# A change to a kernel

A Trainium2 kernel in raw Bass. Each change is traced through the code before it is run; then its result is given, and at the end why.

## The inputs

From the reference program:

~~~python
kernel_name = 'mk_vit_tower_cls_d1_tok_img768_r4_3d304e'
~~~

The reference program's inputs, by name, type and shape:

~~~text
x: float32 [128, 224, 224, 3]
cls_tok: float32 [1, 1, 192]
L0_tok_W: float32 [3840, 192]
L0_tok_b: float32 [192]
L0_attn_Wq: float32 [192, 192]
L0_attn_Wk: float32 [192, 192]
L0_attn_Wv: float32 [192, 192]
L0_attn_Wo: float32 [192, 192]
L0_attn_anchor_w: float32 [6, 32, 6]
L0_attn_anchors: float32 [6, 6]
L0_attn_lam: float32 [6]
L0_ffn_weight_t: int8 [192, 192]
L0_ffn_bias: float32 [192]
~~~

## The kernel

This version passes the check below. Parts that the changes do not touch are left out, as marked.

~~~python
from contextlib import ExitStack
import concourse.bass as bass
from concourse import mybir
F32 = mybir.dt.float32
F32R = mybir.dt.float32r
BF16 = mybir.dt.bfloat16
I8 = mybir.dt.int8
ALU = mybir.AluOpType
ACT = mybir.ActivationFunctionType
AX_X = mybir.AxisListType.X
B, IMG, CH = 128, 224, 3
PT = 16
G = IMG // PT
HR = PT // 2
D = 192
H, HD = 6, 32
HG = H // 2
NTOK = G * G + 1
TP = NTOK + 1
TC = TP // 2
DC = D // 2
DA = 128
DB = D - DA
BIAS_LO = 96
NF = HR * PT
OW = HG * (HD + 1)
EA = 6
QR = PT // 4
TH = 16
MID, TOP, BOTTOM = range(3)
LN_EPS = 1e-5
SCALE = HD ** -0.5
ACT_INV = 50.0
EFF = 0.02 * 0.01
MAGIC = 12582912.0
# ... lines 36 to 41 stand in the diff
    def plus(self, j):
        return At(self.k, self.r + j, self.mod)
    @property
    def fixed(self):
        return isinstance(self.k, int)
    @property
    def n(self):
        return self.k * self.mod + self.r
    @property
    def slot(self):
        return self.r % self.mod
    def within(self, count):
        return not self.fixed or 0 <= self.n < count
    def reuses(self, slots):
        return not self.fixed or self.n >= slots
    def count(self, per, more):
        return self.k * (self.mod * per) + (self.r * per + more)
    def landed(self, per):
        return (self.k + (self.r // self.mod + 1)) * per
    def before(self, per):
        return (self.k + self.r // self.mod) * per
def vit_block(nc, x, cls_tok, tok_w, tok_b, wq, wk, wv, wo, anchor_w, anchors, lam, ffn_w, ffn_b, out):
    h_dram = nc.dram_tensor("h_scratch", (B, TP, D), F32).ap()
    xn_dram = nc.dram_tensor("xn_scratch", (B, TP, D), F32).ap()
    x_rows = x.rearrange("(g b) (t q r) w c -> t q b g (r w c)", b=32, q=4, r=QR)
    with ExitStack() as ctx:
        def sb(name, shape, dt=F32, where=ctx):
            return where.enter_context(nc.sbuf_tensor(name, shape, dt))
        def sem(name):
            return ctx.enter_context(nc.semaphore(name))
        banks = [ctx.enter_context(nc.psum_tensor(f"bank{i}", [128, 512], F32)) for i in range(6)]
        o_bank = ctx.enter_context(nc.psum_tensor("o_bank", [128, 2, 512], F32))
        ident = sb("ident", [128, 128])
        wa_hi = sb("wa_hi", [DA, 3, D], F32R)
        wa_lo = sb("wa_lo", [DA, 3, D], F32R)
        wb = sb("wb", [2 * DB, 3, D], F32R)
        wb_rest = sb("wb_rest", [BIAS_LO + 1, 3, D], F32R)
        wo_hi = sb("wo_hi", [DC, 2, D], F32R)
        wo_lo = sb("wo_lo", [DC, 2, D], F32R)
        ffn_w_bf = sb("ffn_w_bf", [DC, 2, D], BF16)
        ffn_bias = sb("ffn_bias", [TC, D])
        minus_half = sb("minus_half", [128, 16])
        h_t = sb("h_t", [B, 2, G + 1, D])
        xn_t = sb("xn_t", [B, G + 1, D])
        stats = sb("stats", [B, 2, G + 1, 6])
        ln = sb("ln", [B, 2, 8, G + 1])
# ... lines 88 to 91 left out
def norm_factors(nc, link, st, v, half):
    link(nc.gpsimd.tensor_tensor(v[0], st[:, :, 1], st[:, :, 4], ALU.add))
    link(nc.gpsimd.tensor_tensor(v[1], st[:, :, 1], st[:, :, 4], ALU.subtract))
    link(nc.gpsimd.tensor_tensor(v[2], st[:, :, 2], st[:, :, 5], ALU.add))
    link(nc.gpsimd.tensor_tensor(v[3], v[1], v[1], ALU.mult))
    link(nc.gpsimd.tensor_scalar(v[4], v[2], 1.0 / D, LN_EPS, ALU.mult, ALU.add))
    link(nc.gpsimd.tensor_scalar(v[5], v[3], 0.25, 0.0, ALU.mult, ALU.add))
    link(nc.gpsimd.tensor_tensor(v[4], v[4], v[5], ALU.add))
    link(nc.gpsimd.tensor_tensor(v[6], v[4], half, ALU.pow))
    link(nc.gpsimd.tensor_scalar(v[7], v[0], -0.5, 0.0, ALU.mult, ALU.add))
def build_tokens(nc, s):
    (ctx, tokens, sb, sem, banks, ident, wa_hi, wa_lo, wb, wb_rest, wo_hi, wo_lo, ffn_w_bf, ffn_bias, minus_half,
     h_dram, xn_dram, x_rows) = (
        s[n] for n in ("ctx", "tokens", "sb", "sem", "banks", "ident", "wa_hi", "wa_lo", "wb", "wb_rest", "wo_hi",
                       "wo_lo", "ffn_w_bf", "ffn_bias", "minus_half", "h_dram", "xn_dram", "x_rows"))
# ... lines 107 to 115 stand in the diff
    pads_stored = sem("pads_stored")
    zeroed = sem("zeroed")
    zeros_made = sem("zeros_made")
    ident_made = sem("ident_made")
    masks_made = sem("masks_made")
    crops_made = sem("crops_made")
    bottom_made = sem("bottom_made")
    crops_copied = sem("crops_copied")
    w_high = sem("w_high")
# ... lines 125 to 302 stand in the diff
    stats_made = sem("stats_made")
# ... lines 304 to 311 stand in the diff
        with eng.Fori(1, G // 2 - 1) as k:
            for r in range(2):
                step(At(k, r, 2))
        for t in range(G - 2, G):
# ... lines 316 to 335 stand in the diff
                for j in range(G):
                    p = j % 2
# ... lines 338 to 352 stand in the diff
                    dve.wait_ge(embedded, t.count(G, j - 1))
                pix = x_t[:, t.slot, :, :].rearrange("p g (r c s u) -> p c s g r u", r=QR, s=3, u=TH)[:, j]
                for c in range(3):
# ... lines 356 to 361 stand in the diff
                dve.wait_ge(embedded, t.count(G, j + 1))
                nc.vector.tensor_tensor(h_t[:, t.slot, j, :], token_bank(j % 2)[:, 0:D], tok_bias[:],
                                        ALU.add).then_inc(h_made, 1)
# ... lines 365 to 400 stand in the diff
                def link(ins):
                    at[0] += 1
                    ins.then_inc(ln_step, 1)
                    pool.wait_ge(ln_step, t.count(LN_PER, at[0]))
                    pool.sem_inc(passed, 1)
                norm_factors(nc, link, st, v, minus_half[:, 0:T])
                if not first:
# ... lines 408 to 430 stand in the diff
        s[n] for n in ("ctx", "attention", "sb", "sem", "banks", "ident", "wa_hi", "wa_lo", "wb", "wb_rest", "wo_hi",
                       "wo_lo", "ffn_w_bf", "ffn_bias", "minus_half", "h_dram", "xn_dram", "out"))
    h_t, xn_t, stats, ln, o_bank = (s[n] for n in ("h_t", "xn_t", "stats", "ln", "o_bank"))
    NS = 3
    ST = 3 * HD
    HP = H // 2
    TW = 64
    OR = TW + HD + 1
# ... lines 439 to 467 left out
    S_BANK, T_BANK, MISC = banks[0:2], banks[2], banks[3:6]
    def wide(bank, parts):
        return bank[0:parts, 0:2 * TP].rearrange("p (a n) -> p a n", a=2)
    def rows(bank):
        return bank[0:TC, 0:2 * D].rearrange("p (a n) -> p a n", a=2)
# ... lines 473 to 479 left out
    last_row_xn = sem("last_row_xn")
    last_row_stored = sem("last_row_stored")
# ... lines 482 to 493 left out
    LAST = (G - 1) % 2
    def images(eng, step):
        first, last = 3 * NS, B - 2 - NS
# ... lines 497 to 504 left out
    with nc.Block() as block:
        @block.sync
        def _(sp):
            def stack(n, dst, row, src):
                sp.dma_start(dst[row * HD:(row + 1) * HD, n.slot, :, :].bitcast(F32), src[:, n.slot, :, :].bitcast(F32))\
                    .then_inc(stacked[n.slot], 16)
# ... lines 511 to 516 left out
            def step(i):
# ... lines 518 to 522 left out
                if b.within(B):
                    if b.reuses(NS):
                        sp.wait_ge(h1_done, b.count(1, 1 - NS))
                    sp.dma_start(h_in[:, b.slot, :, :], h_dram[b.n].rearrange("(c p) d -> p c d", p=TC))\
                        .then_inc(h_landed[b.slot], 16)
                if d.within(B):
                    sp.wait_ge(qhi_done, d.count(1, 1))
                    stack(d, q_st, 0, q_hi)
                    stack(d, q_st, 1, q_hi)
                    sp.wait_ge(qlo_done, d.count(1, 1))
                    stack(d, q_st, 2, q_lo)
                    sp.wait_ge(khi_done, d.count(1, 1))
                    stack(d, k_st, 0, k_hi)
                    stack(d, k_st, 2, k_hi)
                    sp.wait_ge(klo_done, d.count(1, 1))
                    stack(d, k_st, 1, k_lo)
                if a.within(B):
                    sp.wait_ge(mrow_done, a.count(1, 1))
                    sp.dma_start(q_st[ST:ST + 2, a.slot, :, :].bitcast(F32), max_rows[:, a.slot, :].bitcast(F32)).then_inc(max_landed[a.slot], 16)
                if k.within(B):
                    sp.wait_ge(y_done, k.count(1, 1))
# ... lines 544 to 551 stand in the diff
                sp.wait_ge(y_stored[n % NS], 32 * (n // NS + 1))
        @block.tensor
        def _(pe):
            def turn(bank, src, n, width):
                for ic in range(2):
                    for c in range(2):
                        last = pe.transpose(bank[0:width, ic * TP + c * TC:ic * TP + (c + 1) * TC],
                                            src[:, n.slot, c, ic * width:(ic + 1) * width], ident[0:TC, 0:TC])
                return last
# ... lines 561 to 565 left out
            def project_wide(bank, n, w):
                for g in range(2):
                    pairs = products(n, w, slice(g * DC, (g + 1) * DC), slice(0, TP))
                    for i, (weights, inputs) in enumerate(pairs):
                        last = pe.matmul(bank[0:DC, g * TP:(g + 1) * TP], weights, inputs, start=i == 0,
                                         stop=i == len(pairs) - 1)
                return last
            def project_values(bank, n):
                for c in range(2):
                    pairs = products(n, V, slice(0, D), slice(c * TC, (c + 1) * TC))
                    for i, (weights, inputs) in enumerate(pairs):
                        last = pe.matmul(bank[0:TC, c * D:(c + 1) * D], inputs, weights, start=i == 0,
# ... lines 578 to 797 left out
        def _(dve):
# ... lines 799 to 806 left out
            def step(i):
# ... lines 808 to 858 left out
                if has_a:
# ... lines 860 to 864 left out
                    nc.vector.tensor_copy(max_parts[:, a.slot, :, 0:H], neg_max[:, a.slot, :, :]).then_inc(mpart_done, 1)
                    dve.wait_ge(mpart_done, a.count(2, 1))
                    nc.vector.tensor_tensor(max_parts[:, a.slot, :, H:2 * H], neg_max[:, a.slot, :, :],
                                            max_parts[:, a.slot, :, 0:H].bitcast(F32),
                                            ALU.subtract).then_inc(mpart_done, 1)
                if has_f:
# ... lines 871 to 873 left out
                    for ic, rows_in in enumerate((DA, DB)):
                        last = nc.vector.tensor_tensor(x_lo[0:rows_in, f.slot, ic, :], wide(MISC[2], rows_in)[:, ic, :],
                                                       x_hi[0:rows_in, f.slot, ic, :].bitcast(F32), ALU.subtract)
                    last.then_inc(xlo_done, 1)
                if has_c:
                    dve.wait_ge(ahi_done, c.count(1, 1))
                    if c.reuses(NS):
                        dve.wait_ge(op_done, c.count(1, 1 - NS))
                    low_part(a_lo[:, c.slot, :, :], MISC[0], a_hi[:, c.slot, :, :], alo_done)
                if has_e:
                    dve.wait_ge(h1_done, e.count(1, 1))
                    for cc in range(2):
                        last = nc.vector.bn_stats(st2[:, e.slot, cc, :], h1[:, e.slot, cc, :])
                    last.then_inc(st2_done, 1)
            nc.vector.memset(vals[:], 0.0).then_inc(consts, 1)
# ... lines 889 to 895 stand in the diff
            nc.vector.memset(x_lo[DB:BIAS_LO + 1, :, 1, :].bitcast(F32), 1.0).then_inc(consts, 1)
            images(dve, step)
        @block.gpsimd
        def _(pool):
            def step(i):
                e = i.plus(-2)
                if not e.within(B):
                    return
                pool.wait_ge(st2_done, e.count(1, 1))
                st = st2[:, e.slot, :, :]
                v = [ln2[:, e.slot, j, :] for j in range(9)]
                at = [0]
                def link(ins):
                    at[0] += 1
                    ins.then_inc(ln2_step, 1)
                    pool.wait_ge(ln2_step, e.count(LN2_PER, at[0]))
                    pool.sem_inc(passed, 1)
                norm_factors(nc, link, st, v, minus_half[0:TC, 0:2])
                if e.reuses(NS):
                    pool.wait_ge(qt_done, e.count(1, 1 - NS))
                    pool.sem_inc(passed, 1)
                for cc in range(2):
                    nc.gpsimd.tensor_scalar(qx[:, e.slot, cc, :], h1[:, e.slot, cc, :], v[7][:, cc:cc + 1],
                                            v[6][:, cc:cc + 1], ALU.add, ALU.mult).then_inc(ln2_step, 1)
                if e.reuses(NS):
                    pool.wait_ge(y_done, e.count(1, 1 - NS))
                nc.gpsimd.tensor_tensor(hb[:, e.slot, :, :], h1[:, e.slot, :, :],
                                        ffn_bias[:].unsqueeze(1).broadcast_to([TC, 2, D]), ALU.add).then_inc(hb_done, 1)
            made = [0]
            def link_last(ins):
# ... lines 926 to 933 stand in the diff
_OUTS = [((B, NTOK, D), "float32")]
def kernel(**inputs):
    import numpy as _np
    import concourse.bacc as _bacc
    from concourse import mybir as _mybir
    from concourse.bass_utils import run_bass_kernel_spmd as _run
    nc = _bacc.Bacc("TRN2", target_bir_lowering=False, num_devices=1)
    arrays, args = {}, []
    for name in _INS:
# ... lines 943 to 949 stand in the diff
        args.append(nc.dram_tensor(f"in_{name}_dram", a.shape, _mybir.dt.from_np(a.dtype), kind="ExternalInput").ap())
    for i, (shape, dtype) in enumerate(_OUTS):
        dt = _mybir.dt.from_np(_np.dtype(dtype))
        args.append(nc.dram_tensor(f"out_{i}_dram", shape, dt, kind="ExternalOutput").ap())
    vit_block(nc, *args)
    r = _run(nc, [arrays], core_ids=[0])
    return r.results[0]["out_0_dram"]
~~~

## The check

Each version is built for the chip and then run in the instruction-level simulator with its race detector on. The run must end, and the outputs must be finite and agree with the reference within bounds. A version can fail by a data race, a semaphore race, a deadlock, NaN or inf, wrong values, a read of memory that it has not written, or a refusal by the build. The simulator fills memory that was never written with NaN and refuses most reads of bytes that still belong to an earlier tile.

## Change 1, to the kernel above

~~~diff
--- before.py
+++ after.py
@@ -36,6 +36,8 @@
 GROUPS = 5
 INTERIOR, LEFT, RIGHT = range(3)
 Q, K, V, O = range(4)
+RAW_ORDER = (1, 3, 0, 2, 4)
+EARLY = 10
 class At:
     def __init__(self, k, r, mod):
         self.k, self.r, self.mod = k, r, mod
@@ -107,9 +109,30 @@
     h_t, xn_t, stats, ln = (s[n] for n in ("h_t", "xn_t", "stats", "ln"))
     e_t = sb("e_t", [128, 3, 3, 2, 3, D], F32, tokens)
     x_t = sb("x_t", [128, 2, 4, QR * IMG * CH], F32, tokens)
+    xt = sb("xt", [128, 2, 2, 3, B], F32, tokens)
     tok_bias = sb("tok_bias", [B, D], F32, tokens)
+    w_raw = sb("w_raw", [DA, 3, 2, D], F32, tokens)
+    wo_raw = sb("wo_raw", [DC, 2, D], F32, tokens)
+    ffn_raw = sb("ffn_raw", [DC, 2, D], I8, tokens)
+    an_row = sb("an_row", [DB + 1, H, EA], F32, tokens)
+    lam_row = sb("lam_row", [DB + 1, H], F32, tokens)
+    kb_row = sb("kb_row", [DB + 1, H, HD], F32, tokens)
+    m_right = sb("m_right", [NF, 1], F32, tokens)
+    m_left = sb("m_left", [NF, 1], F32, tokens)
+    assert GROUPS * 6 == 2 * (G + 1)
+    raw = h_t[:].rearrange("p a j d -> p (a j d)").rearrange("p (g m s d) -> p g m s d", g=GROUPS, m=2, s=3)
+    w_of = [raw[:, RAW_ORDER.index(g)] for g in range(GROUPS)]
+    pairs = xn_t[:].rearrange("p j d -> p (j d)")[:, 0:2 * 6 * D].rearrange("p (i m s d) -> p i m s d", i=2, m=2, s=3)
+    left_pair, right_pair = pairs[:, 0], pairs[:, 1]
+    bias = slice(DB, DB + 1)
+    aw_row = xt[bias].rearrange("p a m c b -> p (a m c b)")[:, 0:H * HD * EA].rearrange("p (h d e) -> p h d e", h=H, d=HD)
+    upper, lower = slice(0, 64), slice(64, 128)
+    x_half = [sem(f"x_half{i}") for i in range(2)]
     x_landed = [sem(f"x_landed{i}") for i in range(2)]
-    w_landed = sem("w_landed")
+    left_landed = sem("left_landed")
+    right_landed = sem("right_landed")
+    whole_landed = sem("whole_landed")
+    anchors_landed = sem("anchors_landed")
     small_landed = sem("small_landed")
     biases_landed = sem("biases_landed")
     cls_landed = sem("cls_landed")
@@ -125,178 +148,6 @@
     bias_step = sem("bias_step")
     prep = sem("prep")
     passed = sem("passed")
-    w_turned = sem("w_turned")
-    with ExitStack() as setup:
-        assert GROUPS * 6 == 2 * (G + 1)
-        raw = h_t[:].rearrange("p a j d -> p (a j d)").rearrange("p (g m s d) -> p g m s d", g=GROUPS, m=2, s=3)
-        w_raw = xn_t[0:DC].rearrange("p j d -> p (j d)")[:, 0:8 * (DA + 2 * DB)].rearrange(
-            "p (i a n) -> p i a n", i=4, a=2)
-        ffn_raw = sb("ffn_raw", [DC, 2, D], I8, setup)
-        aw_row = sb("aw_row", [DB + 1, H, HD, EA], F32, setup)
-        an_row = sb("an_row", [DB + 1, H, EA], F32, setup)
-        lam_row = sb("lam_row", [DB + 1, H], F32, setup)
-        kb_row = sb("kb_row", [DB + 1, H, HD], F32, setup)
-        m_right = sb("m_right", [NF, 1], F32, setup)
-        m_left = sb("m_left", [NF, 1], F32, setup)
-        space = x_t[:, 1, :, :].rearrange("p g n -> p (g n)")[:, 0:4 * 6 * D].rearrange("p (j m s d) -> p j m s d", j=4, m=2, s=3)
-        left_pair, right_pair, masked = space[:, 0], space[:, 1], space[:, 2:4]
-        upper, lower = slice(0, 64), slice(64, 128)
-        bias = slice(DB, DB + 1)
-        def crop(row, col, p=slice(0, 128)):
-            return e_t[p, row, col]
-        def by_group(ap):
-            return ap.rearrange("p (j g d) -> p g d j", g=2, d=HD)
-        def grouped(ap):
-            return ap.rearrange("p (g d j) -> p g d j", g=2, d=HD)
-        def weight(i, chunk, dst, p0, p1):
-            src = banks[i][p0:p1, chunk * D:(chunk + 1) * D]
-            dst = dst[p0:p1, i, :]
-            return (src, dst) if i == V else (by_group(src), grouped(dst))
-        with nc.Block() as block:
-            @block.sync
-            def _(sp):
-                def load(dst, src, landed=small_landed):
-                    sp.dma_start(dst, src).then_inc(landed, 16)
-                sp.dma_start(raw.rearrange("p g m s d -> p (g m s d)"), s["tok_w"].rearrange("p g m s d -> p (g m s d)"))\
-                    .then_inc(w_landed, 16)
-                for i, w in enumerate(("wq", "wk", "wv", "wo")):
-                    by_half = s[w].rearrange("(a p) n -> p a n", p=DC)
-                    load(w_raw[:, i, :, 0:D], by_half)
-                    if i != O:
-                        load(w_raw[:, i, :, D:DA + 2 * DB], by_half[:, :, DA:D])
-                load(aw_row[bias], s["anchor_w"].rearrange("h d e -> (h d e)").rearrange("(o n) -> o n", o=1))
-                load(an_row[bias], s["anchors"].rearrange("h e -> (h e)").rearrange("(o n) -> o n", o=1))
-                load(lam_row[bias], s["lam"].rearrange("(o n) -> o n", o=1))
-                load(ffn_raw[:].bitcast(mybir.dt.int32), s["ffn_w"].rearrange("(a p) n -> p a n", p=DC))
-                for q in range(4):
-                    sp.dma_start(x_t[32 * q:32 * q + 32, 0, :, :], x_rows[0, q]).then_inc(x_landed[0], 16)
-                load(tok_bias[:], s["tok_b"].rearrange("(o n) -> o n", o=1).broadcast_to([B, D]), biases_landed)
-                load(ffn_bias[:], s["ffn_b"].rearrange("(o n) -> o n", o=1).broadcast_to([TC, D]), biases_landed)
-                sp.wait_ge(biases_landed, 32)
-            @block.gpsimd
-            def _(pool):
-                pool.memset(ident[:], 0.0).then_inc(zeroed, 1)
-                pool.wait_ge(zeroed, 1)
-                pool.affine_select(out=ident[:], in_=ident[:], compare_op=ALU.not_equal, fill=1.0, base=0,
-                                   pattern=[[-1, 128]], channel_multiplier=1).then_inc(ident_made, 1)
-                pool.memset(minus_half[:], -0.5).then_inc(ident_made, 1)
-                w = [raw[lower, g] for g in range(GROUPS)]
-                full, left, right = (crop(BOTTOM, col, lower) for col in (INTERIOR, LEFT, RIGHT))
-                pool.wait_ge(w_landed, 16)
-                pool.wait_ge(masks_made, 2)
-                nc.gpsimd.tensor_tensor(left, w[0], w[2], ALU.add).then_inc(bottom_made, 1)
-                nc.gpsimd.tensor_tensor(right, w[0], w[4], ALU.add).then_inc(bottom_made, 1)
-                for i, (pair, mask) in enumerate(((w[4], m_left), (w[2], m_right))):
-                    nc.gpsimd.tensor_scalar(masked[lower, i, :, 1, :], pair[:, :, 1, :], mask[lower, 0:1], None,
-                                            ALU.mult).then_inc(bottom_made, 1)
-                pool.wait_ge(bottom_made, 4)
-                nc.gpsimd.tensor_tensor(full, left, w[4], ALU.add).then_inc(bottom_made, 1)
-                pool.wait_ge(bottom_made, 5)
-                for i, side in enumerate((left, right)):
-                    nc.gpsimd.tensor_tensor(side[:, :, 1, :], side[:, :, 1, :], masked[lower, i, :, 1, :], ALU.add)\
-                        .then_inc(bottom_made, 1)
-                pool.wait_ge(small_landed, 16 * (7 + 4))
-                nc.gpsimd.tensor_tensor(aw_row[bias], aw_row[bias],
-                                        an_row[bias].unsqueeze(2).broadcast_to([1, H, HD, EA]), ALU.mult)\
-                    .then_inc(bias_step, 1)
-            @block.tensor
-            def _(pe):
-                pe.wait_ge(ident_made, 2)
-                pe.wait_ge(small_landed, 16 * (7 + 4))
-                for i in range(4):
-                    for ic in range(2):
-                        for oc in range(2):
-                            rows = slice(ic * DA, (ic + 1) * DA) if i != O else slice(ic * DC, (ic + 1) * DC)
-                            last = pe.transpose(banks[i][0:DA if i != O else DC, ic * D + oc * DC:ic * D + (oc + 1) * DC],
-                                                w_raw[:, i, oc, rows], ident[0:DC, 0:DC])
-                last.then_inc(w_turned, 1)
-            @block.scalar
-            def _(act):
-                def high(src, dst, done, **scale):
-                    nc.scalar.activation(dst, src, ACT.Copy, **scale).then_inc(done, 1)
-                def kept(row, p):
-                    full = crop(row, INTERIOR, p)
-                    high(full[:, :, 2, :], crop(row, LEFT, p)[:, :, 2, :], crops_copied)
-                    high(full[:, :, 0, :], crop(row, RIGHT, p)[:, :, 0, :], crops_copied)
-                act.wait_ge(crops_made, 5)
-                kept(MID, slice(0, 128))
-                act.wait_ge(crops_made, 7)
-                act.wait_ge(crops_copied, 2)
-                for row, p in ((TOP, lower), (BOTTOM, upper)):
-                    for col in range(3):
-                        high(crop(MID, col, p), crop(row, col, p), crops_copied)
-                act.wait_ge(crops_made, 7 + 3)
-                kept(TOP, upper)
-                act.wait_ge(small_landed, 16 * (7 + 4))
-                high(ffn_raw[:], ffn_w_bf[:], w_high)
-                act.wait_ge(w_turned, 1)
-                for i in (Q, K, V):
-                    scale = {"scale": SCALE} if i == K else {}
-                    for chunk, dst in enumerate((wa_hi, wb)):
-                        high(*weight(i, chunk, dst, 0, DA), w_high, **scale)
-                high(banks[O][0:DC, 0:2 * D].rearrange("p (a n) -> p a n", a=2), wo_hi[:], w_high)
-                act.wait_ge(bottom_made, 5)
-                kept(BOTTOM, lower)
-            @block.vector
-            def _(dve):
-                dve.wait_ge(ident_made, 2)
-                diag = ident[:, :].rearrange("p (a b) -> p a b", b=PT)
-                for mask, cols in ((m_right, slice(0, HR)), (m_left, slice(HR, PT))):
-                    nc.vector.tensor_reduce(out=mask[:], in_=diag[:, :, cols], axis=mybir.AxisListType.XY,
-                                            op=ALU.add).then_inc(masks_made, 1)
-                dve.wait_ge(masks_made, 2)
-                def add(out, a, b):
-                    nc.vector.tensor_tensor(out, a, b, ALU.add).then_inc(crops_made, 1)
-                def masked_add(out, pair, mask, p):
-                    nc.vector.scalar_tensor_tensor(out=out[:, :, 1, :], in0=pair[:, :, 1, :], scalar=mask[p, 0:1],
-                                                   in1=out[:, :, 1, :], op0=ALU.mult, op1=ALU.add).then_inc(crops_made, 1)
-                def complete(row, p, base, left_half, right_half, made):
-                    w0 = base[:, 0]
-                    full, left, right = (crop(row, col, p) for col in (INTERIOR, LEFT, RIGHT))
-                    add(left, w0, left_half)
-                    add(right, w0, right_half)
-                    dve.wait_ge(crops_made, made + 1)
-                    add(full, left, right_half)
-                    dve.wait_ge(crops_made, made + 3)
-                    masked_add(left, right_half, m_left, p)
-                    masked_add(right, left_half, m_right, p)
-                def low(dst, src, hi, i):
-                    if i == K:
-                        ins = nc.vector.scalar_tensor_tensor(out=dst, in0=src, scalar=SCALE, in1=hi.bitcast(F32),
-                                                             op0=ALU.mult, op1=ALU.subtract)
-                    else:
-                        ins = nc.vector.tensor_tensor(dst, src, hi.bitcast(F32), ALU.subtract)
-                    ins.then_inc(prep, 1)
-                dve.wait_ge(w_landed, 16)
-                everything = slice(0, 128)
-                add(left_pair, raw[:, 1], raw[:, 2])
-                add(right_pair, raw[:, 3], raw[:, 4])
-                dve.wait_ge(crops_made, 2)
-                complete(MID, everything, raw, left_pair, right_pair, 2)
-                complete(TOP, upper, raw[upper], raw[upper, 1], raw[upper, 3], 7)
-                dve.wait_ge(w_high, 8)
-                for i in (Q, K, V):
-                    src, hi = weight(i, 0, wa_hi, 0, DA)
-                    low(weight(i, 0, wa_lo, 0, DA)[1], src, hi, i)
-                    src, hi = weight(i, 1, wb, DB, 2 * DB)
-                    low(hi, src, hi, i)
-                low(wo_lo[:], banks[O][0:DC, 0:2 * D].rearrange("p (a n) -> p a n", a=2), wo_hi[:], O)
-                nc.vector.tensor_copy(wb_rest[0:DB, :, :], wb[0:DB, :, :].bitcast(F32)).then_inc(prep, 1)
-                nc.vector.memset(wb_rest[DB:BIAS_LO, :, :].bitcast(F32), 0.0).then_inc(prep, 1)
-                nc.vector.memset(wb_rest[BIAS_LO:BIAS_LO + 1, :, :].bitcast(F32), 0.0).then_inc(prep, 1)
-                dve.wait_ge(bias_step, 1)
-                nc.vector.tensor_reduce(out=kb_row[bias], in_=aw_row[bias], axis=AX_X, op=ALU.add).then_inc(bias_step, 1)
-                dve.wait_ge(bias_step, 2)
-                nc.vector.tensor_tensor(kb_row[bias], kb_row[bias], lam_row[bias].unsqueeze(2).broadcast_to([1, H, HD]),
-                                        ALU.mult).then_inc(bias_step, 1)
-                dve.wait_ge(bias_step, 3)
-                dve.wait_ge(prep, 7 + 1 + 2)
-                key_bias = by_group(kb_row[bias].rearrange("p h d -> p (h d)"))
-                nc.vector.tensor_copy(grouped(wb_rest[bias, K, :]), key_bias).then_inc(bias_step, 1)
-                dve.wait_ge(bias_step, 4)
-                nc.vector.tensor_tensor(grouped(wb_rest[BIAS_LO:BIAS_LO + 1, K, :]), key_bias,
-                                        grouped(wb_rest[bias, K, :]).bitcast(F32), ALU.subtract).then_inc(bias_step, 1)
-    xt = sb("xt", [128, 2, 2, 3, B], F32, tokens)
     turned = sem("turned")
     embedded = sem("embedded")
     h_made = sem("h_made")
@@ -304,8 +155,29 @@
     ln_step = sem("ln_step")
     h_stored = [sem(f"h_stored{i}") for i in range(2)]
     xn_stored = sem("xn_stored")
+    SMALL = 16 * 5
+    ROW = "p g (r w) -> p g r w"
+    HALF = IMG * CH // 2
+    def crop(row, col, p=slice(0, 128)):
+        return e_t[p, row, col]
+    def by_group(ap):
+        return ap.rearrange("p (j g d) -> p g d j", g=2, d=HD)
+    def grouped(ap):
+        return ap.rearrange("p (g d j) -> p g d j", g=2, d=HD)
     def token_bank(p):
         return banks[4 + p]
+    def load_row(eng, t, quarters):
+        for q in quarters:
+            eng.dma_start(x_t[32 * q:32 * q + 32, t.slot, :, :], x_rows[t.n, q]).then_inc(x_landed[t.slot], 16)
+    def load_half_row(eng, half, quarters, landed):
+        cols = slice(half * HALF, half * HALF + HALF)
+        for q in quarters:
+            dst = x_t[32 * q:32 * q + 32, 0, :, :].rearrange(ROW, r=QR)[:, :, :, cols]
+            src = x_rows[0, q].rearrange(ROW, r=QR)[:, :, :, cols]
+            for g in range(4):
+                eng.dma_start(dst[:, g], src[:, g]).then_inc(landed, 16)
+    def row_landed(t):
+        return t.before(64) if t.slot == 0 else t.landed(64)
     def rows(eng, step):
         for t in range(2):
             step(At(0, t, 2))
@@ -316,20 +188,32 @@
             step(At(0, t, 2))
     def row_kind(t):
         return TOP if t.fixed and t.n == 0 else BOTTOM if t.fixed and t.n == G - 1 else MID
+    def opens(t, j):
+        return t.fixed and t.n == 0 and j == 0
     LN_PER = 10
     with nc.Block() as block:
         @block.sync
         def _(sp):
+            def load(dst, src, landed):
+                sp.dma_start(dst, src).then_inc(landed, 16)
+            for g, landed in ((1, left_landed), (2, left_landed), (3, right_landed), (4, right_landed), (0, whole_landed)):
+                load(w_of[g], s["tok_w"][:, RAW_ORDER.index(g)], landed)
+            load_half_row(sp, 0, (0, 1), x_half[0])
+            load(tok_bias[:], s["tok_b"].rearrange("(o n) -> o n", o=1).broadcast_to([B, D]), biases_landed)
+            load_half_row(sp, 1, (0, 1), x_half[1])
+            for i, w in enumerate(("wq", "wk", "wv")):
+                load(w_raw[:, i, :, :], s[w], small_landed)
+            load(wo_raw[:], s["wo"], small_landed)
+            load(ffn_raw[:].bitcast(mybir.dt.int32), s["ffn_w"].rearrange("(a p) n -> p a n", p=DC), small_landed)
+            load(ffn_bias[:], s["ffn_b"].rearrange("(o n) -> o n", o=1).broadcast_to([TC, D]), biases_landed)
             def step(t):
                 if t.fixed and t.n == 0:
                     return
-                if t.fixed and t.n == 1:
-                    sp.wait_ge(cls_landed, 16)
                 if t.reuses(2):
                     sp.wait_ge(turned, t.count(G, -G))
-                for q in range(4):
-                    sp.dma_start(x_t[32 * q:32 * q + 32, t.slot, :, :], x_rows[t.n, q]).then_inc(x_landed[t.slot], 16)
+                load_row(sp, t, (0, 1))
             rows(sp, step)
+            sp.wait_ge(biases_landed, 32)
         @block.tensor
         def _(pe):
             def step(t):
@@ -338,15 +222,81 @@
                     pe.wait_ge(turned, t.count(G, j + 1))
                     if not (t.fixed and t.n == 0 and j < 2):
                         pe.wait_ge(h_made, t.count(G, j - 1))
+                    if t.fixed and t.n == 0:
+                        if j == 0:
+                            pe.wait_ge(crops_made, 10)
+                            pe.wait_ge(crops_copied, 5)
+                        if j == G - 1:
+                            pe.wait_ge(crops_made, 12)
+                            pe.wait_ge(crops_copied, 7)
+                    if t.fixed and t.n == G - 1 and j == 0:
+                        pe.wait_ge(bottom_made, 7)
+                        pe.wait_ge(crops_copied, 12)
                     col = LEFT if j == 0 else RIGHT if j == G - 1 else INTERIOR
                     for c in range(6):
                         last = pe.matmul(token_bank(p)[:, 0:D], xt[:, p, c // 3, c % 3, :],
                                          e_t[:, row_kind(t), col, c // 3, c % 3, :], start=c == 0, stop=c == 5)
                     last.then_inc(embedded, 1)
             rows(pe, step)
+        @block.scalar
+        def _(act):
+            def high(src, dst, done, **scale):
+                nc.scalar.activation(dst, src, ACT.Copy, **scale).then_inc(done, 1)
+            def kept(row, p):
+                full = crop(row, INTERIOR, p)
+                high(full[:, :, 2, :], crop(row, LEFT, p)[:, :, 2, :], crops_copied)
+                high(full[:, :, 0, :], crop(row, RIGHT, p)[:, :, 0, :], crops_copied)
+            act.dma_start(aw_row, s["anchor_w"].rearrange("h d e -> (h d e)").rearrange("(o n) -> o n", o=1))\
+                .then_inc(anchors_landed, 16)
+            act.dma_start(an_row[bias], s["anchors"].rearrange("h e -> (h e)").rearrange("(o n) -> o n", o=1))\
+                .then_inc(anchors_landed, 16)
+            act.dma_start(lam_row[bias], s["lam"].rearrange("(o n) -> o n", o=1)).then_inc(anchors_landed, 16)
+            act.wait_ge(left_landed, 32)
+            load_half_row(act, 0, (2, 3), x_half[0])
+            load_half_row(act, 1, (2, 3), x_half[1])
+            load_row(act, At(0, 1, 2), (2, 3))
+            act.wait_ge(crops_made, 4)
+            kept(MID, slice(0, 128))
+            act.wait_ge(crops_made, 5)
+            act.wait_ge(crops_copied, 2)
+            high(crop(MID, LEFT, lower), crop(TOP, LEFT, lower), crops_copied)
+            high(crop(MID, INTERIOR, lower), crop(TOP, INTERIOR, lower), crops_copied)
+            act.wait_ge(crops_made, 9)
+            kept(TOP, upper)
+            high(crop(MID, RIGHT, lower), crop(TOP, RIGHT, lower), crops_copied)
+            for col in (LEFT, INTERIOR, RIGHT):
+                high(crop(MID, col, upper), crop(BOTTOM, col, upper), crops_copied)
+            act.wait_ge(small_landed, SMALL)
+            high(ffn_raw[:], ffn_w_bf[:], w_high)
+            for i in (Q, K, V):
+                scale = {"scale": SCALE} if i == K else {}
+                for chunk, dst in enumerate((wa_hi, wb)):
+                    high(w_raw[:, i, chunk, :], dst[:, i, :], w_high, **scale)
+            high(wo_raw[:], wo_hi[:], w_high)
+            act.wait_ge(bottom_made, 5)
+            kept(BOTTOM, lower)
+            def step(t):
+                if t.reuses(2):
+                    act.wait_ge(turned, t.count(G, -G))
+                    load_row(act, t, (2, 3))
+            rows(act, step)
         @block.vector
         def _(dve):
-            nc.vector.memset(h_t[:, 1, G, :], 0.0).then_inc(zeros_made, 1)
+            def add(out, a, b):
+                nc.vector.tensor_tensor(out, a, b, ALU.add).then_inc(crops_made, 1)
+            def masked_add(out, pair, mask, p):
+                nc.vector.scalar_tensor_tensor(out=out[:, :, 1, :], in0=pair[:, :, 1, :], scalar=mask[p, 0:1],
+                                               in1=out[:, :, 1, :], op0=ALU.mult, op1=ALU.add).then_inc(crops_made, 1)
+            def low(dst, src, hi, i):
+                if i == K:
+                    ins = nc.vector.scalar_tensor_tensor(out=dst, in0=src, scalar=SCALE, in1=hi.bitcast(F32),
+                                                         op0=ALU.mult, op1=ALU.subtract)
+                else:
+                    ins = nc.vector.tensor_tensor(dst, src, hi.bitcast(F32), ALU.subtract)
+                ins.then_inc(prep, 1)
+            def low_weights(i):
+                low(wa_lo[:, i, :], w_raw[:, i, 0, :], wa_hi[:, i, :], i)
+                low(wb[DB:2 * DB, i, :], w_raw[DB:2 * DB, i, 1, :], wb[DB:2 * DB, i, :], i)
             def turn(t, j):
                 p = j % 2
                 if not (t.fixed and t.n == 0 and j < 2):
@@ -356,6 +306,11 @@
                     last = nc.vector.transpose(xt[:, p, :, c, :].rearrange("p m (g b) -> p g m b", b=32), pix[:, c])
                 last.then_inc(turned, 1)
             def token(t, j):
+                if t.fixed and t.n == 0 and j == 12:
+                    dve.wait_ge(bottom_made, 2)
+                if t.fixed and t.n == 1 and j == 0:
+                    dve.wait_ge(bottom_made, 5)
+                    dve.wait_ge(pads_stored, 32)
                 if j == 0 and not (t.fixed and t.n < 2):
                     dve.wait_ge(h_stored[t.slot], t.before(16))
                     dve.wait_ge(ln_step, t.count(LN_PER, -LN_PER))
@@ -365,36 +320,134 @@
             def measure(t, j):
                 dve.wait_ge(h_made, t.count(G, j + 1))
                 nc.vector.bn_stats(stats[:, t.slot, j, :], h_t[:, t.slot, j, :]).then_inc(stats_made, 1)
+            dve.wait_ge(ident_made, 2)
+            diag = ident[:, :].rearrange("p (a b) -> p a b", b=PT)
+            for mask, cols in ((m_right, slice(0, HR)), (m_left, slice(HR, PT))):
+                nc.vector.tensor_reduce(out=mask[:], in_=diag[:, :, cols], axis=mybir.AxisListType.XY,
+                                        op=ALU.add).then_inc(masks_made, 1)
+            nc.vector.memset(wb_rest[DB:BIAS_LO, :, :].bitcast(F32), 0.0).then_inc(prep, 1)
+            nc.vector.memset(wb_rest[BIAS_LO:BIAS_LO + 1, :, :].bitcast(F32), 0.0).then_inc(prep, 1)
+            dve.wait_ge(anchors_landed, 48)
+            nc.vector.tensor_tensor(aw_row, aw_row, an_row[bias].unsqueeze(2).broadcast_to([1, H, HD, EA]), ALU.mult)\
+                .then_inc(bias_step, 1)
+            dve.wait_ge(bias_step, 1)
+            nc.vector.tensor_reduce(out=kb_row[bias], in_=aw_row, axis=AX_X, op=ALU.add).then_inc(bias_step, 1)
+            dve.wait_ge(bias_step, 2)
+            nc.vector.tensor_tensor(kb_row[bias], kb_row[bias], lam_row[bias].unsqueeze(2).broadcast_to([1, H, HD]),
+                                    ALU.mult).then_inc(bias_step, 1)
+            dve.wait_ge(bias_step, 3)
+            dve.wait_ge(prep, 2)
+            key_bias = by_group(kb_row[bias].rearrange("p h d -> p (h d)"))
+            nc.vector.tensor_copy(grouped(wb_rest[bias, K, :]), key_bias).then_inc(bias_step, 1)
+            dve.wait_ge(bias_step, 4)
+            nc.vector.tensor_tensor(grouped(wb_rest[BIAS_LO:BIAS_LO + 1, K, :]), key_bias,
+                                    grouped(wb_rest[bias, K, :]).bitcast(F32), ALU.subtract).then_inc(bias_step, 1)
+            everything = slice(0, 128)
+            full, left, right = (crop(MID, col) for col in (INTERIOR, LEFT, RIGHT))
+            dve.wait_ge(left_landed, 32)
+            add(left_pair, w_of[1], w_of[2])
+            dve.wait_ge(right_landed, 32)
+            add(right_pair, w_of[3], w_of[4])
+            dve.wait_ge(whole_landed, 16)
+            dve.wait_ge(crops_made, 2)
+            add(left, w_of[0], left_pair)
+            dve.wait_ge(crops_made, 3)
+            add(full, left, right_pair)
+            dve.wait_ge(masks_made, 2)
+            dve.wait_ge(crops_made, 4)
+            masked_add(left, right_pair, m_left, everything)
+            add(right[:, :, 1:3, :], w_of[0][:, :, 1:3, :], right_pair[:, :, 1:3, :])
+            dve.wait_ge(crops_made, 6)
+            masked_add(right, left_pair, m_right, everything)
+            full, left, right = (crop(TOP, col, upper) for col in (INTERIOR, LEFT, RIGHT))
+            add(left, w_of[0][upper], w_of[1][upper])
+            dve.wait_ge(crops_made, 8)
+            add(full, left, w_of[3][upper])
+            dve.wait_ge(crops_made, 9)
+            masked_add(left, w_of[3][upper], m_left, upper)
             def step(t):
-                dve.wait_ge(x_landed[t.slot], t.landed(64))
                 for j in range(G):
-                    turn(t, j)
-                    if t.fixed and t.n == 0 and j == 2:
-                        dve.wait_ge(cls_landed, 16)
-                        nc.vector.bn_stats(stats[:, 0, G, :], h_t[:, 0, G, :])
+                    if opens(t, j):
+                        dve.wait_ge(x_half[0], 256)
+                        turn(t, 0)
+                        add(right[:, :, 1:3, :], w_of[0][upper, :, 1:3, :], w_of[3][upper, :, 1:3, :])
+                        turn(t, 1)
+                        dve.wait_ge(crops_made, 11)
+                        masked_add(right, w_of[1][upper], m_right, upper)
+                        continue
+                    if j + 1 < G:
+                        if t.fixed and t.n == 0 and j + 1 == G // 2:
+                            dve.wait_ge(x_half[1], 256)
+                        turn(t, j + 1)
+                    elif not (t.fixed and t.n == G - 1):
+                        dve.wait_ge(x_landed[t.plus(1).slot], row_landed(t.plus(1)))
+                        turn(t.plus(1), 0)
+                    if t.fixed and t.n == 0:
+                        if j == 1:
+                            dve.wait_ge(crops_made, 12)
+                            dve.wait_ge(biases_landed, 32)
+                        if j == G - 1:
+                            dve.wait_ge(cls_landed, 16)
+                            nc.vector.bn_stats(stats[:, 0, G, :], h_t[:, 0, G, :])
                     if j > 0:
                         token(t, j - 1)
                         measure(t, j - 1)
-                    elif not (t.fixed and t.n == 0):
+                    else:
                         token(t.plus(-1), G - 1)
                         measure(t.plus(-1), G - 1)
+                    if t.fixed and t.n == 1:
+                        if j == 2:
+                            dve.wait_ge(w_high, 8)
+                            low_weights(Q)
+                        if j == 5:
+                            low_weights(K)
+                        if j == 8:
+                            low_weights(V)
+                        if j == 10:
+                            low(wo_lo[:], wo_raw[:], wo_hi[:], O)
+                        if j == 12:
+                            nc.vector.tensor_copy(wb_rest[0:DB, :, :], wb[0:DB, :, :].bitcast(F32)).then_inc(prep, 1)
                 if t.fixed and t.n == G - 1:
                     token(t, G - 1)
                     measure(t, G - 1)
             rows(dve, step)
         @block.gpsimd
         def _(pool):
+            pool.memset(ident[:], 0.0).then_inc(zeroed, 1)
+            pool.wait_ge(zeroed, 1)
+            pool.affine_select(out=ident[:], in_=ident[:], compare_op=ALU.not_equal, fill=1.0, base=0,
+                               pattern=[[-1, 128]], channel_multiplier=1).then_inc(ident_made, 1)
+            pool.memset(minus_half[:], -0.5).then_inc(ident_made, 1)
+            full, left, right = (crop(BOTTOM, col, lower) for col in (INTERIOR, LEFT, RIGHT))
+            w0, w2, w4 = (w_of[g][lower] for g in (0, 2, 4))
+            pool.wait_ge(whole_landed, 16)
+            pool.wait_ge(left_landed, 32)
+            pool.wait_ge(right_landed, 32)
+            pool.wait_ge(masks_made, 2)
+            pool.wait_ge(crops_made, 12)
+            nc.gpsimd.tensor_tensor(left, w0, w2, ALU.add).then_inc(bottom_made, 1)
+            nc.gpsimd.tensor_tensor(right[:, :, 1:3, :], w0[:, :, 1:3, :], w4[:, :, 1:3, :], ALU.add).then_inc(bottom_made, 1)
+            for i, (pair, mask) in enumerate(((w4, m_left), (w2, m_right))):
+                nc.gpsimd.tensor_scalar(pairs[lower, i, :, 1, :], pair[:, :, 1, :], mask[lower, 0:1], None,
+                                        ALU.mult).then_inc(bottom_made, 1)
+            pool.wait_ge(bottom_made, 4)
+            nc.gpsimd.tensor_tensor(full, left, w4, ALU.add).then_inc(bottom_made, 1)
+            pool.wait_ge(bottom_made, 5)
+            for i, side in enumerate((left, right)):
+                nc.gpsimd.tensor_tensor(side[:, :, 1, :], side[:, :, 1, :], pairs[lower, i, :, 1, :], ALU.add)\
+                    .then_inc(bottom_made, 1)
+            pool.wait_ge(bottom_made, 7)
+            pool.memset(h_t[:, 1, G, :], 0.0).then_inc(zeros_made, 1)
             pool.dma_start(h_t[:, 0, G, :], s["cls_tok"][0, 0:1, :].broadcast_to([B, D])).then_inc(cls_landed, 16)
             pool.wait_ge(zeros_made, 1)
             pool.dma_start(h_dram[:, NTOK, :], h_t[:, 1, G, :]).then_inc(pads_stored, 16)
             pool.dma_start(xn_dram[:, NTOK, :], h_t[:, 1, G, :]).then_inc(pads_stored, 16)
             def step(t):
-                if t.fixed and t.n == G - 1:
-                    return
                 first = t.fixed and t.n == 0
-                T = G + 1 if first else G
+                last = t.fixed and t.n == G - 1
+                T = G + 1 if first else EARLY if last else G
                 p = t.slot
-                pool.wait_ge(stats_made, t.count(G, G))
+                pool.wait_ge(stats_made, t.count(G, EARLY if last else G))
                 st = stats[:, p, 0:T, :]
                 v = [ln[:, p, i, 0:T] for i in range(8)]
                 at = [0]
@@ -408,23 +461,25 @@
                     pool.wait_ge(xn_stored, t.count(16, 16))
                     pool.sem_inc(passed, 1)
                 for j in range(T):
-                    last = nc.gpsimd.tensor_scalar(xn_t[:, j, :], h_t[:, p, j, :], ln[:, p, 7, j:j + 1],
+                    norm = nc.gpsimd.tensor_scalar(xn_t[:, j, :], h_t[:, p, j, :], ln[:, p, 7, j:j + 1],
                                                    ln[:, p, 6, j:j + 1], ALU.add, ALU.mult)
-                last.then_inc(ln_step, 1)
+                norm.then_inc(ln_step, 1)
                 pool.wait_ge(ln_step, t.count(LN_PER, LN_PER))
                 pool.sem_inc(passed, 1)
                 if first:
                     pool.dma_start(h_dram[:, 0, :], h_t[:, 0, G, :]).then_inc(cls_landed, 16)
                     pool.dma_start(xn_dram[:, 0, :], xn_t[:, G, :]).then_inc(xn_stored, 16)
                 at_token = t.n * G + 1
-                pool.dma_start(h_dram[:, bass.ds(at_token, G), :], h_t[:, p, 0:G, :]).then_inc(h_stored[p], 16)
-                pool.dma_start(xn_dram[:, bass.ds(at_token, G), :], xn_t[:, 0:G, :]).then_inc(xn_stored, 16)
+                pool.dma_start(xn_dram[:, bass.ds(at_token, T), :] if last else xn_dram[:, bass.ds(at_token, G), :],
+                               xn_t[:, 0:T if last else G, :]).then_inc(xn_stored, 16)
+                if not last:
+                    pool.dma_start(h_dram[:, bass.ds(at_token, G), :], h_t[:, p, 0:G, :]).then_inc(h_stored[p], 16)
             rows(pool, step)
             pool.wait_ge(pads_stored, 32)
             pool.wait_ge(cls_landed, 32)
             for p in range(2):
                 pool.wait_ge(h_stored[p], 16 * (G // 2 - p))
-            pool.wait_ge(xn_stored, 16 * G)
+            pool.wait_ge(xn_stored, 16 * (G + 1))
 def build_attention(nc, s):
     (ctx, attention, sb, sem, banks, ident, wa_hi, wa_lo, wb, wb_rest, wo_hi, wo_lo, ffn_w_bf, ffn_bias, minus_half,
      h_dram, xn_dram, out) = (
@@ -544,8 +599,8 @@
                     sp.dma_start(out[k.n, 0:TC, :], y[:, k.slot, 0, :]).then_inc(y_stored[k.slot], 16)
                     sp.dma_start(out[k.n, TC:NTOK, :], y[0:NTOK - TC, k.slot, 1, :]).then_inc(y_stored[k.slot], 16)
             sp.dma_start(h_dram[:, (G - 1) * G + 1:NTOK, :], h_t[:, LAST, 0:G, :]).then_inc(last_row_stored, 16)
-            sp.wait_ge(last_row_xn, G)
-            sp.dma_start(xn_dram[:, (G - 1) * G + 1:NTOK, :], xn_t[:, 0:G, :]).then_inc(last_row_stored, 16)
+            sp.wait_ge(last_row_xn, G - EARLY)
+            sp.dma_start(xn_dram[:, (G - 1) * G + 1 + EARLY:NTOK, :], xn_t[:, EARLY:G, :]).then_inc(last_row_stored, 16)
             sp.wait_ge(last_row_stored, 32)
             images(sp, step)
             for n in range(B - NS, B):
@@ -889,7 +944,7 @@
             dve.wait_ge(consts, 1)
             nc.vector.memset(vals[:, :, :, :, HD:HD + 1], 1.0).then_inc(consts, 1)
             dve.wait_ge(last_row_ln, 9)
-            for j in range(G):
+            for j in range(EARLY, G):
                 nc.vector.tensor_scalar(xn_t[:, j, :], h_t[:, LAST, j, :], ln[:, LAST, 7, j:j + 1],
                                         ln[:, LAST, 6, j:j + 1], ALU.add, ALU.mult).then_inc(last_row_xn, 1)
             nc.vector.memset(k_st[ST:ST + 2, :, :, :].bitcast(F32), 1.0).then_inc(consts, 1)
@@ -926,8 +981,8 @@
                 made[0] += 1
                 ins.then_inc(last_row_ln, 1)
                 pool.wait_ge(last_row_ln, made[0])
-            norm_factors(nc, link_last, stats[:, LAST, 0:G, :], [ln[:, LAST, i, 0:G] for i in range(8)],
-                         minus_half[:, 0:G])
+            norm_factors(nc, link_last, stats[:, LAST, EARLY:G, :], [ln[:, LAST, i, EARLY:G] for i in range(8)],
+                         minus_half[:, 0:G - EARLY])
             images(pool, step)
 _INS = ["x", "cls_tok", "L0_tok_W", "L0_tok_b", "L0_attn_Wq", "L0_attn_Wk", "L0_attn_Wv", "L0_attn_Wo",
         "L0_attn_anchor_w", "L0_attn_anchors", "L0_attn_lam", "L0_ffn_weight_t", "L0_ffn_bias"]
@@ -943,7 +998,14 @@
         a = _np.ascontiguousarray(inputs[name])
         if name == "L0_tok_W":
             a = a.reshape(4, 2, 2, PT, GROUPS, CH, D).transpose(0, 2, 3, 5, 1, 4, 6).reshape(4, 2, 3, TH, 2, GROUPS, D)
-            a = _np.ascontiguousarray(a.transpose(0, 1, 3, 5, 4, 2, 6).reshape(128, GROUPS, 2, 3, D))
+            a = _np.ascontiguousarray(a.transpose(0, 1, 3, 5, 4, 2, 6).reshape(128, GROUPS, 2, 3, D)[:, RAW_ORDER])
+        if name in ("L0_attn_Wq", "L0_attn_Wk", "L0_attn_Wv"):
+            a = a.T
+            if name != "L0_attn_Wv":
+                a = a.reshape(D, HG, 2, HD).transpose(0, 2, 3, 1).reshape(D, D)
+            a = _np.ascontiguousarray(_np.stack([a[0:DA], _np.concatenate([a[DA:D], a[DA:D]])], axis=1))
+        if name == "L0_attn_Wo":
+            a = _np.ascontiguousarray(a.T.reshape(2, DC, D).transpose(1, 0, 2))
         if a.dtype == _np.int8:
             a = a.view(_np.int32)
         arrays[f"in_{name}_dram"] = a
~~~

### Trace

1. Hunks in order.
   - Constants `RAW_ORDER`, `EARLY` are added.
   - New buffers: `xt` moved up, `w_raw`, `wo_raw`, small rows. `raw` aliases `h_t`, `pairs` aliases `xn_t`, `aw_row` aliases `xt`. New landing semaphores.
   - The setup block goes, with its PE transposes and the `w_turned` wait.
   - `load_half_row`, `row_landed` and `opens` are added.
   - SP, PE, ACT, DVE and Pool streams are merged into one block; Pool now normalises 10 tokens of the last row.
   - The attention block handles tokens 10..13.
   - The host permutes `tok_W` and pre-transposes weights.

2. Weight group order. The host gives slot p the group `RAW_ORDER[p]`; `w_of[g]` uses `RAW_ORDER.index(g)`, and the load uses the same index on `tok_w`. Slots: g1→0, g3→1, g0→2, g2→3, g4→4, each 1152 floats: 5 x 1152 = 5760 = 2 x 15 x 192. Consistent.

3. Projection weights. The former path wrote `j*64+g*32+d` to `(g d j)` on `wq.T`. The host's `reshape(D, HG, 2, HD).transpose(0, 2, 3, 1)` gives the same for Wq and Wk, and leaves Wv alone. Rows 128..191 are duplicated into 128 rows, so `w_raw[DB:2 * DB, i, 1, :]` equals the former bank rows. Wo becomes [96, 2, 192]. Load shapes match. `low` inputs start at partition 64 and 64, or 0 and 0: one quadrant each.

4. Can tokens overwrite raw weights still being read?
   - `h_t[:, 0, j]` begins at 192j: tokens 0..5 lie in g1, 6..11 in g3, 12..13 and the class row (2688) in g0. Pool never reads g1 or g3.
   - DVE's last use of either is increment 12, and `token(0, 0)` follows `dve.wait_ge(crops_made, 12)`.
   - Token 12 waits `bottom_made` 2; Pool's first two operations are its only g0 readers.
   - Row 1 starts at 2880, over g0, g2, g4. It waits `bottom_made` 5, and operation 5 (`full`) is the last reader of g4.
   - The class DMA and the zero memset follow `pool.wait_ge(bottom_made, 7)`, with `crops_made` 12 already awaited.
   All overlaps are ordered.

5. `crops_made` by number: 1, 2 pairs; 3 MID left; 4 MID full; 5 left masked; 6 MID right s=1..2; 7 right masked; 8 TOP left; 9 TOP full; 10 left masked; 11 right; 12 right masked. DVE waits on 2, 3, 4, 6, 8, 9, 11 stand before the dependent reads. That matters, since the Trainium skill states that consecutive VectorE operations do not make a read-after-write safe.

6. `crops_copied`: 1, 2 MID sides; 3, 4 TOP left and interior lower; 5, 6 TOP sides upper; 7 TOP right lower; 8..10 BOTTOM upper; 11, 12 BOTTOM sides lower.
   - Does ACT collide with DVE on a side? On MID, ACT writes left s=2 and right s=0; after `crops_made` 4 DVE writes only left s=1 and right s=1..2 there. Disjoint.
   - Is right s=0 read unwritten? MID right is first copied after 2 copies and `crops_made` 9, so it is filled.
   - PE's first trip waits 10 and 5, covering TOP left and interior. Trip 13 waits 12 and 7, covering TOP right. Row 13 waits `bottom_made` 7 and 12 copies.

7. `pairs` takes 2304 of the 2880 floats of `xn_t`. Pool overwrites its s=1 part only after `crops_made` 12, waits 4 and 5 before reading it, and waits 7 before normalising into `xn_t`.

8. `aw_row` takes 1152 of 1536 floats of `xt` at partition 64. The three DMAs on `anchors_landed`, one of them into `aw_row`, are met by `anchors_landed` 48; the last reader of `aw_row` is the reduce, waited as `bias_step` 2, before `turn(0, 0)`. The two memsets of `wb_rest` reach `prep` 2 before the key bias lands there.

9. First image row. Each half has 2 quarters x 4 groups x 16 = 128 from SP and 128 from ACT; DVE waits 256, the whole sum. Half width is 336 = 7 x 48 columns, and turn 7 waits `x_half[1]`. Later rows receive 32 + 32 = 64. `row_landed` for row 2 is `At(0, 2, 2).before(64)` = 64; middle row 7 (k=3) gives 256 for rows 1, 3, 5, 7; row 12 gives 384; row 13 gives 448. Both refilling engines wait `turned` (n-1)*14, so no later increment can satisfy an earlier wait.

10. Does turning one token ahead lock up? At row 0, j=1, turn 2 needs `embedded` 1; PE needs crops 10 and 5, both made without more DVE work. Generally turn j+1 needs token j-1 embedded, which needs `h_made` for j-3; done. At j=13, `turn(t+1, 0)` needs (n+1)*14-1, that is token 12, which needs tokens through 10 made at j=11. At the next j=0, turn 1 needs token 13 embedded, which needs tokens through 11. No cycle. Banks 4 and 5 alternate, with PE behind `h_made`, so a PE write never meets a DVE read in one bank.

11. Pool and ACT startup: Pool needs crops 12, which DVE reaches after `x_half[0]`; ACT issues its part after `left_landed`. ACT's weight casts give 1 + 6 + 1 = 8 `w_high`, met at row 1, j=2. `small_landed` is 5 x 16 = 80. `cls_landed` 16: the second class DMA follows `stats_made` 14, itself behind DVE's wait. No loop of waits.

12. Last row. `stats_made` 13*14+10 opens 10 tokens. The xn store covers rows 183..192; attention stores 193..196, four tokens, and waits `G - EARLY` = 4. Factors use columns 10..13 with nine steps. `xn_stored` totals 15 x 16, matching `16 * (G + 1)`. `h_stored` still expects 7 and 6 rows, and the last row is stored by SP later. Pool's 0..9 and DVE's 10..13 are disjoint.

13. Space. Large tokens buffers: 23040 + 11520 + 41472 + 86016 + 6144 + 4608 + 1536 + 768 = 175104 bytes; smaller rows about 1400; printed constants 16080. About 192600 against the about 208 KiB usable that the Trainium skill gives; lines 88..91 are left out. About 20 KB remain.

14. No fault emerged. The riskiest new access is token writing over raw weights in `h_t`, closed by `crops_made` 12 and the `bottom_made` 2 and 5 waits. Next is the split row load, closed by its full-sum waits. The forecast is a pass, with residual risk in builder rules for the new DMA shapes.

Verdict before the run: it passes the check (chance of passing: 84 in 100).

### Result

The version passed the check. It also gave the right result on a Trainium2 chip.

## Why change 1 passed

A near version failed with a data race:

~~~text
RaceCondition: Serialization hazard (Pool instruction with Q7 core 0 writing SBUF partitions 64-79 then Pool instruction with Q7 core 4 writing SBUF partitions 64-79): the earlier instruction is Pool instruction #15 and engine Pool is only synchronized with Pool instructions through #13 when the current instruction issues; two Q7 cores both reading, or both writing, the same 16 SBUF partitions at the same time can corrupt data and hang the Pool engine (seen on trn2 hardware). Make the Pool engine wait for the earlier instruction's completion before it issues the current one.
Earlier instruction:
[cut]
~~~

From that version to this one (the hunks that bear on the fault; 6 others are left out):

~~~diff
--- before.py
+++ after.py
@@ -429,14 +427,15 @@
             pool.wait_ge(crops_made, 12)
             nc.gpsimd.tensor_tensor(left, w0, w2, ALU.add).then_inc(bottom_made, 1)
-            nc.gpsimd.tensor_tensor(right, w0, w4, ALU.add).then_inc(bottom_made, 1)
+            nc.gpsimd.tensor_tensor(right[:, :, 1:3, :], w0[:, :, 1:3, :], w4[:, :, 1:3, :], ALU.add).then_inc(bottom_made, 1)
             for i, (pair, mask) in enumerate(((w4, m_left), (w2, m_right))):
                 nc.gpsimd.tensor_scalar(pairs[lower, i, :, 1, :], pair[:, :, 1, :], mask[lower, 0:1], None,
                                         ALU.mult).then_inc(bottom_made, 1)
             pool.wait_ge(bottom_made, 4)
-            nc.gpsimd.tensor_tensor(full[:, :, 1, :], left[:, :, 1, :], w4[:, :, 1, :], ALU.add).then_inc(bottom_made, 1)
+            nc.gpsimd.tensor_tensor(full, left, w4, ALU.add).then_inc(bottom_made, 1)
             pool.wait_ge(bottom_made, 5)
             for i, side in enumerate((left, right)):
                 nc.gpsimd.tensor_tensor(side[:, :, 1, :], side[:, :, 1, :], pairs[lower, i, :, 1, :], ALU.add)\
                     .then_inc(bottom_made, 1)
+            pool.wait_ge(bottom_made, 7)
             pool.memset(h_t[:, 1, G, :], 0.0).then_inc(zeros_made, 1)
             pool.dma_start(h_t[:, 0, G, :], s["cls_tok"][0, 0:1, :].broadcast_to([B, D])).then_inc(cls_landed, 16)
@@ -444,5 +443,4 @@
             pool.dma_start(h_dram[:, NTOK, :], h_t[:, 1, G, :]).then_inc(pads_stored, 16)
             pool.dma_start(xn_dram[:, NTOK, :], h_t[:, 1, G, :]).then_inc(pads_stored, 16)
-            pool.wait_ge(bottom_made, 7)
             def step(t):
                 first = t.fixed and t.n == 0
~~~

The delicate place is on Pool, where the operand start changes. The last two `bottom_made` adds write `side[:, :, 1, :]` on `lower`, starting at partition 64, so Q7 core 0 serves partitions 64-79. The next Pool instruction, `pool.memset(h_t[:, 1, G, :], 0.0)`, starts at partition 0, so core 4 serves them. Different bytes do not help: the message forbids two cores writing the same 16 partitions at once.

Here `pool.wait_ge(bottom_made, 7)` stands directly before the memset. All seven increments must have arrived, so both adds are complete. The near version had that wait only after the memset and the DMA starts. Its last earlier wait was `pool.wait_ge(bottom_made, 5)`, which covers `full` but neither add. The message's gap, #15 against synchronised through #13, fits that: #13 likely `full`, #15 likely the second add, although the cut text names no lines.

The reverse change, from the `minus_half` memset to `left` on `lower`, is closed by `pool.wait_ge(masks_made, 2)`: DVE makes the masks after `ident_made` 2, which includes that memset.

The rule is the message's; the Trainium skill agrees that consecutive Pool instructions are no barrier between cores.

The trace in hindsight. Steps 4, 6 and 9 to 11 carry most of the forecast: raw-weight reuse, side copies, row loads and the turn-ahead order. The line that mattered is quoted in step 4, "follow `pool.wait_ge(bottom_made, 7)`", but as a guard for the overwritten weights. No step asks which Q7 core serves partitions 64-79 when the start moves from 64 to 0, so step 14's "riskiest new access" misses it. Recounted: 5760 floats, 256 per half, 64, 256, 384 and 448 landed, 175104 and 16080 bytes, rows 183..192 and 193..196 all hold. Step 13 rested partly on left-out lines 88..91. The result settles that the buffers fit, though not the exact total, and step 14's doubt about the builder's rules for the new DMA shapes.

To carry over. When Pool work on a partition slice is placed beside Pool work starting at another partition, map the Q7 cores from each operand's start and require a wait on the earlier instruction's completion before the later one issues, even where the bytes differ.
